# A change to a kernel

A Trainium2 kernel in Tile. Each change is traced through the code before it is run; then its result is given, and at the end why.

## The inputs

From the reference program:

~~~python
kernel_name = 'mk_audio_tower_d1_tok_aud1d512_400009'
~~~

The reference program's inputs, by name, type and shape:

~~~text
x: float32 [32, 160000]
L0_attn_W_Q: float32 [8, 512, 64]
L0_attn_W_K: float32 [8, 512, 64]
L0_attn_W_V: float32 [8, 512, 64]
L0_attn_W_G: float32 [512, 512]
L0_attn_W_O: float32 [512, 512]
L0_attn_gn_weight: float32 [512]
L0_attn_gn_bias: float32 [512]
L0_ffn_W: float32 [256, 512]
L0_ffn_B_param: float32 [256, 512]
L0_ffn_attn_cos: float32 [256, 512]
L0_ffn_attn_sin: float32 [256, 512]
L0_ffn_proj_cos_w: float32 [512, 256]
L0_ffn_proj_sin_w: float32 [512, 256]
~~~

## The kernel

This version passes the check below. Parts that the changes do not touch are left out, as marked.

~~~python
import heapq
import math
from contextlib import ExitStack
import numpy as np
import concourse.bass as bass
import concourse.tile as tile
from concourse import mybir
from concourse._compat import with_exitstack
from concourse.masks import make_identity
F32 = mybir.dt.float32
I32 = mybir.dt.int32
I16 = mybir.dt.int16
AF = mybir.ActivationFunctionType
ALU = mybir.AluOpType
AX = mybir.AxisListType
PSUM = bass.MemoryType.PSUM
DRAM = bass.MemoryType.DRAM
P = 128
HOP = 512
H, DH = 8, 64
NF = 256
LUT = 4096
NC4 = HOP // P
EPS = 1e-5
SHARE = dict(rows=5.0, copy=2.5, norm=11.0, turn=0.7, rotary=4.2, scores=6.4, exps=1.5, head=3.5,
             pair=0.8, gate=3.5, silu=0.8, group=7.0, affine=5.0)
TIMES = dict(rows=3, copy=5, norm=2, turn=4, rotary=4, scores=4, exps=1, head=8, pair=4, gate=1,
             silu=1, group=1, affine=1)
WHOLE = sum(SHARE[k] * TIMES[k] for k in SHARE)
RING = 8
UNITS = 32
SLOT = 24
STARTS = (0, 4, 7, 9, 11, 13, 15, 17, 19, 21, 23, 25, 27, 29, 32, 35)
NT = 3
TWO_PI32 = float(np.float32(2.0 * np.pi))
ANG = TWO_PI32 / LUT
PI32 = TWO_PI32 / 2.0
TO_IDX = float(np.float32(LUT / (2.0 * np.pi)))
RSQRT_SEED = 0x5F3759DF
DMA_NS = 500.0
class Plan:
    WAIT = 300.0
    LAND = 2500.0
    OWN = 0.8
    def __init__(self):
        self.ops = []
        self.other = {}
    def add(self, key, eng, dur, fn, r=(), w=(), other=None):
        if other:
            self.other[len(self.ops)] = other
        self.ops.append((key, eng, dur, fn, tuple(r), tuple(w)))
    def named(self, name):
        return {x for o in self.ops for x in (*o[4], *o[5]) if x[0] == name}
    def lend(self, t, e, at, free, ready, coming):
        if ready["ACT"] or free["ACT"] > t or (coming["ACT"] and coming["ACT"][0][0] <= t):
            return None
        while coming["DVE"] and coming["DVE"][0][0] <= t:
            _, i = heapq.heappop(coming["DVE"])
            heapq.heappush(ready["DVE"], (self.ops[i][0], i))
        for o in sorted(ready["DVE"])[int(free["DVE"] <= t):]:
            if o[1] in self.other:
                start = max(free["ACT"], at[o[1]])
                if coming["ACT"] and coming["ACT"][0][0] < start + self.OWN * self.other[o[1]][0]:
                    continue
                ready["DVE"].remove(o)
                heapq.heapify(ready["DVE"])
                return o[1], start
        return None
    def emit(self):
        ops = self.ops
        after = [[] for _ in ops]
        count = [0] * len(ops)
        writer, readers = {}, {}
        for i, (_, _, _, _, r, w) in enumerate(ops):
            before = set()
            for x in r:
# ... lines 77 to 83 left out
            for b in before:
                after[b].append(i)
            count[i] = len(before)
            for x in r:
                readers.setdefault(x, []).append(i)
            for x in w:
                writer[x] = i
                readers[x] = []
        at = [0.0] * len(ops)
        free, ready, coming = {}, {}, {}
        for _, eng, _, _, _, _ in ops:
            free.setdefault(eng, 0.0)
            ready.setdefault(eng, [])
            coming.setdefault(eng, [])
        for i, n in enumerate(count):
            if n == 0:
                heapq.heappush(coming[ops[i][1]], (0.0, i))
        left = len(ops)
        while left:
            best = None
            for e in free:
                if ready[e]:
                    t = free[e]
                elif coming[e]:
                    t = max(free[e], coming[e][0][0])
                else:
                    continue
                if best is None or t < best[0]:
                    best = (t, e)
            t, e = best
            lent = self.lend(t, e, at, free, ready, coming)
            if lent:
                i, t = lent
                e = "ACT"
                dur, fn = self.other[i]
            else:
                while coming[e] and coming[e][0][0] <= t:
                    _, i = heapq.heappop(coming[e])
                    heapq.heappush(ready[e], (ops[i][0], i))
# ... lines 123 to 125 left out
            free[e] = t + dur
            end = t + dur + (self.LAND if e == "SP" else 0.0)
            left -= 1
            for j in after[i]:
                same = ops[j][1] == e and e != "SP"
                at[j] = max(at[j], end + (0.0 if same else self.WAIT))
                count[j] -= 1
                if count[j] == 0:
                    heapq.heappush(coming[ops[j][1]], (at[j], j))
        return max(free.values())
@with_exitstack
def tile_audio_tower(ctx: ExitStack, tc: tile.TileContext, t: dict, out: bass.AP):
    nc = tc.nc
    n_seq, S = t["frames"].shape[0], t["frames"].shape[3]
    STEP = (S - 1) // NT
    N = S - STEP * (NT - 1)
    assert STEP + 1 == N <= P
    ROW0 = [i * STEP for i in range(NT)]
    N_RING = 2
    N_X, N_IX, N_TRIG, N_HOT, N_PA = 2, 5, 2, 4, 4
    const = ctx.enter_context(tc.tile_pool(name="const", bufs=1))
    psum = ctx.enter_context(tc.tile_pool(name="psum", bufs=1, space=PSUM))
    dram = ctx.enter_context(tc.tile_pool(name="dram", bufs=1, space=DRAM))
    ident = const.tile([P, P], F32, name="ident")
    make_identity(nc, ident)
    xT_d = dram.tile([P, NC4, n_seq * S], F32, name="xT_d")
    sums_d = dram.tile([NF // UNITS, 2, n_seq, UNITS, S], F32, name="sums_d")
    f_d = dram.tile([NF // UNITS, P, 2, NC4, UNITS], F32, name="f_d")
    wv_d = dram.tile([NC4, P, HOP], F32, name="wv_d")
    h_d = dram.tile([n_seq, S, HOP], F32, name="h_d")
    class Buffers:
        def __init__(self, name, pool, psum):
# ... lines 158 to 161 left out
            def sb(key, *shape):
                return pool.tile([P, *shape], F32, name=f"{name}_{key}")
            self.ring = [sb(f"ring{i}", HOP) for i in range(N_RING)]
            self.u = sb("u", NC4, S)
            self.dec = [
# ... lines 167 to 174 left out
            self.prob = sb("prob", H, NT, S)
            wide = self.prob.rearrange("p a b s -> p (a b s)")
            self.wide = wide
            self.table, self.turn = (
                wide[:, a * NT * S : a * NT * S + 4 * S].rearrange("p (i s) -> p i s", s=S)
                for a in (H - 4, H - 2))
            self.raw = wide[:, H * NT * S - 2 * S :].rearrange("p (i s) -> p i s", s=S)
            self.room = self.probs[:3]
            self.hres = wide[:, : NT * HOP].rearrange("p (i d) -> p i d", d=HOP)
            self.sqT = wide[:, : NC4 * S].rearrange("p (c s) -> p c s", s=S)
            k = NC4 * S
            self.rT = wide[:H, k : k + S]
            self.of_head = wide[:, k + S : k + S + NC4 * H].rearrange("p (c h) -> p c h", h=H)
            k += S + NC4 * H
            self.head_w = wide[:H, k : k + NC4 * P].rearrange("p (c d) -> p c d", d=P)
            self.mx = [sb(f"mx{i}", 2) for i in range(2)]
            for key in ("sm", "gv", "gr", "gu"):
                setattr(self, key, sb(key, NT, H))
            self.st = sb("st", NT, nc.vector.BN_STATS_DIM)
            self.mv = sb("mv", NT, 2)
            for key in ("lv", "lr", "lu"):
                setattr(self, key, sb(key, NT))
            self.W = psum.tile([P, 4, 512], F32, name=f"{name}_W")
        def k(self, key, *i):
            return (self.name, key, *i)
        def banks(self, *i):
            return [self.k("W", x) for x in i]
        def every(self, key, n):
            return [self.k(key, x) for x in range(n)]
        def load(self, plan, key, src, r=()):
            i = self.n_ring % N_RING
            self.n_ring += 1
            plan.add(key, "SP", DMA_NS, lambda: nc.sync.dma_start(self.ring[i], src), r,
                     (self.k("ring", i),))
            return i
    def copy(plan, key, eng, n, dst, src, r, w):
        if eng == "ACT":
            plan.add(key, eng, 220 + 0.833 * n, lambda: nc.scalar.copy(dst, src), r, w)
        else:
            plan.add(key, eng, 160 + 1.042 * n, lambda: nc.vector.tensor_copy(dst, src), r, w,
                     (220 + 0.833 * n, lambda: nc.scalar.copy(dst, src)))
    def rsqrt(plan, key, val, r, u, kv, kr, ku, early):
        def seed():
            nc.vector.tensor_scalar(
                u.bitcast(I32), val.bitcast(I32), 1, None, ALU.logical_shift_right
            )
            nc.vector.tensor_scalar(
                r.bitcast(I32), u.bitcast(I32), -1.0, float(RSQRT_SEED), ALU.mult, ALU.add
            )
        def newton():
            for _ in range(3):
                nc.vector.scalar_tensor_tensor(u, r, -0.5, r, ALU.mult, ALU.mult)
                nc.vector.tensor_tensor(u, u, val, ALU.mult)
                nc.vector.scalar_tensor_tensor(r, u, 1.5, r, ALU.add, ALU.mult)
        def patient():
            for _ in range(3):
                nc.gpsimd.tensor_tensor(u, r, r, ALU.mult)
                nc.gpsimd.tensor_tensor(u, u, val, ALU.mult)
                nc.gpsimd.tensor_scalar(u, u, -0.5, 1.5, ALU.mult, ALU.add)
                nc.gpsimd.tensor_tensor(r, r, u, ALU.mult)
# ... lines 235 to 237 left out
        else:
            plan.add(key, "POOL", 13000, patient, (kv,), (kr, ku))
    def layernorm(plan, key, x, early):
        for i in range(NT):
            def stats(i=i):
                nc.vector.bn_stats(x.st[:N, i, :], x.h[:N, i, :])
                nc.vector.bn_aggr(x.mv[:N, i, :], x.st[:N, i, :])
# ... lines 245 to 261 left out
    def transposed(plan, key, x):
        for c in range(NC4):
            def go(c=c):
                for i in range(NT):
                    nc.tensor.transpose(
                        x.W[:, c, ROW0[i] : ROW0[i] + N], x.h[:N, i, c * P : (c + 1) * P],
                        ident[:N, :N],
                    )
            plan.add(key, "PE", 400, go, x.rows_of, x.banks(c))
    def rows(plan, key, x, lhsT, src, r, order=range(NT), src_r=(), banks=(0, 1, 2)):
        for c in range(NC4):
            k = x.load(plan, key, src[c], src_r)
            for to, i in zip(banks, order):
                plan.add(
                    key, "PE", 970,
                    lambda c=c, i=i, k=k, to=to: nc.tensor.matmul(
                        x.W[:N, to, :], lhsT[:, c, ROW0[i] : ROW0[i] + N], x.ring[k],
                        start=(c == 0), stop=(c == NC4 - 1)
                    ),
                    (*r, x.k("ring", k)), x.banks(to),
                )
    def columns(plan, key, x, bank, src):
        k = x.load(plan, key, src)
        w = x.ring[k].rearrange("p (c n) -> p c n", n=P)
        for c in range(NC4):
            plan.add(
                key, "PE", 600,
                lambda c=c: nc.tensor.matmul(x.W[:, bank, :S], w[:, c, :], x.xnT[:, c, :],
                                             start=(c == 0), stop=(c == NC4 - 1)),
                (x.k("xnT"), x.k("ring", k)), x.banks(bank),
            )
    def attention(plan, keys, sq, x, eng, swap_m=None):
        done = [0.0]
        def step(stage=None):
            if stage:
                done[0] += SHARE[stage]
            return keys(done[0] / WHOLE)
        def residual(key, load):
            for i in range(NT):
                f0 = 1 if i and not load else 0
                d, s = h_d[sq, ROW0[i] + f0 : ROW0[i] + N, :], x.h[f0:N, i, :]
                if load:
                    plan.add(key, "SP", DMA_NS, lambda d=d, s=s: nc.sync.dma_start(s, d),
                             (("h_d", sq),), x.rows_of)
                else:
                    plan.add(key, "SP", DMA_NS, lambda d=d, s=s: nc.sync.dma_start(d, s),
                             x.rows_of, (("h_d", sq),))
        hs, probs, room, us = x.rows_of, x.probs, x.room, x.every("u", 2)
# ... lines 310 to 346 left out
        def scores(g):
            key = step("scores")
            qk, kq = x.qk[g % 2], x.k("u", g % 2)
            for i in range(NT):
                b = (g * NT + i) % 2 * 2
                m, km = x.mx[(g * NT + i) % 2], x.k("mx", (g * NT + i) % 2)
                def go(i=i, b=b):
                    for a in range(2):
                        nc.tensor.matmul(
                            x.W[:N, b + a, :S], qk[a * DH : a * DH + DH, 0, ROW0[i] : ROW0[i] + N],
                            qk[a * DH : a * DH + DH, 1, :], start=True, stop=True)
# ... lines 358 to 372 left out
        key = step("exps")
        for a0 in (0, H // 2):
            def exps(a0=a0):
                if eng == "DVE":
                    nc.scalar.activation(x.prob[:N, a0 : a0 + H // 2], x.prob[:N, a0 : a0 + H // 2],
                                         AF.Exp)
                for a in range(a0, a0 + H // 2):
                    for i in range(NT if eng == "ACT" else 0):
                        nc.scalar.activation(x.prob[:N, a, i, :], x.prob[:N, a, i, :], AF.Exp,
                                             accum_out=x.sm[:N, i, a : a + 1])
                if a0:
                    nc.scalar.activation(x.lu[:1, 0:1], x.lu[:1, 0:1], AF.Silu)
# ... lines 385 to 394 left out
        for hd in range(H):
# ... lines 396 to 400 left out
            for jj in range(NT):
                j = NT - 1 - jj
                def go(a=a, jj=jj, j=j):
                    for i in range(NT):
                        nc.tensor.transpose(
                            x.W[:N, jj, ROW0[i] : ROW0[i] + N],
                            x.prob[:N, a, i, ROW0[j] : ROW0[j] + N], ident[:N, :N],
                        )
                plan.add(key, "PE", 400, go, (probs[a],), x.banks(jj))
            def decayed(a=a, d=d):
                window = x.dec[d][:N].rearrange("p (a s) -> p a s", a=1)
                w3 = bass.AP(
                    tensor=window.tensor, offset=window.offset,
                    ap=[list(window.ap[0]), [STEP, NT], [1, S]],
                )
                nc.vector.tensor_tensor(x.prob[:N, a], x.W[:N, :NT, :S], w3, ALU.mult)
# ... lines 417 to 420 left out
            for jj in range(NT):
                def go(g=hd // 2, jj=jj):
                    for b in range(2):
                        nc.tensor.matmul(
                            x.W[b * DH : (b + 1) * DH, 3, :S],
                            x.v[:N, jj, g, b * DH : (b + 1) * DH],
                            x.prob[:N, 2 * g + b, jj, :], start=(jj == 0), stop=(jj == NT - 1))
# ... lines 428 to 431 left out
        key = step("gate")
# ... lines 433 to 437 left out
        key = step("group")
        def tables():
            nc.sync.dma_start(x.of_head, t["of_head"])
            nc.sync.dma_start(x.head_w, t["head_w"])
# ... lines 442 to 449 left out
            def sums(i=i):
                for c in range(NC4):
                    nc.tensor.matmul(x.W[:N, 0, i * H : (i + 1) * H],
                                     x.sqT[:, c, ROW0[i] : ROW0[i] + N], x.of_head[:, c, :],
                                     start=(c == 0), stop=(c == NC4 - 1))
            plan.add(key, "PE", 820, sums, room, x.banks(0))
        def variance():
            f = lambda tl: tl[:N].rearrange("p i h -> p (i h)")
            nc.vector.scalar_tensor_tensor(f(x.gv), f(x.sm), EPS, f(x.sm), ALU.mult, ALU.mult)
            nc.vector.scalar_tensor_tensor(
                f(x.gv), x.W[:N, 0, : NT * H], 1.0 / DH, f(x.gv), ALU.mult, ALU.add)
# ... lines 461 to 463 left out
        def factors():
            for i in range(NT):
                nc.tensor.transpose(x.W[:H, 1, ROW0[i] : ROW0[i] + N], x.gr[:N, i, :], ident[:N, :N])
        plan.add(step("turn"), "PE", 400, factors, (x.k("gr"),), x.banks(1))
        plan.add(step(), "DVE", 500,
                 lambda: nc.vector.tensor_copy(x.rT, x.W[:H, 1, :S]), x.banks(1), (room[1],))
        key = step("turn")
        for c in range(NC4):
            plan.add(key, "PE", 610,
                     lambda c=c: nc.tensor.matmul(x.W[:, c, :S], x.head_w[:, c, :], x.rT,
                                                  start=True, stop=True),
                     room[1:], x.banks(c))
        key = step("affine")
        plan.add(key, "DVE", 1460,
                 lambda: nc.vector.tensor_tensor(x.sqT, x.yT, x.W[:, :, :S], ALU.mult),
                 (*hs, *x.banks(0, 1, 2, 3)), room[:2])
        residual(step(), True)
        for c in range(NC4):
            plan.add(key, "DVE", 530,
                     lambda c=c: nc.vector.scalar_tensor_tensor(
                         x.u[:, c, :], x.sqT[:, c, :], gnb[:, c : c + 1], x.u[:, c, :],
                         ALU.add, ALU.mult),
                     room[:2], us)
        rows(plan, step("rows"), x, x.u, t["wo"], us)
        plan.add(step("copy"), "DVE", 1760,
                 lambda: nc.vector.tensor_tensor(x.h[:N], x.h[:N], W3, ALU.add),
                 x.banks(0, 1, 2), hs)
        residual(step(), False)
        layernorm(plan, step("norm"), x, swap_m is not None)
        transposed(plan, step("turn"), x)
        key = step("copy")
        copy(plan, key, eng, NC4 * S, x.u, x.W[:, :, :S], x.banks(0, 1, 2, 3), us)
        plan.add(key, "SP", DMA_NS,
                 lambda: nc.sync.dma_start(xT_d[:, :, sq * S : (sq + 1) * S], x.u),
                 us, (("xT_d", sq),))
    def output(plan, key, sq, x, second=False):
        room, hs, sums, us = x.room, x.rows_of, x.u, x.every("u", 2)
        hres, h, order = x.hres, x.h, (0, 1, 2)
        if second:
            wide = x.wide[:, 3 * NT * S : 3 * NT * S + 2 * NT * HOP]
            hres, h = (wide[:, i * NT * HOP : (i + 1) * NT * HOP].rearrange("p (i d) -> p i d", d=HOP)
                       for i in range(2))
            sums, us, room, hs, order = x.xnT, [x.k("xnT")], x.probs[3:5], x.probs[4:7], (3, 0, 1)
        plan.add(key, "SP", 1, lambda: None, (), us)
        for b in range(NF // UNITS):
            m, r0 = b * UNITS // P, b * UNITS % P
            plan.add(key, "SP", DMA_NS,
                     lambda m=m, r0=r0, b=b: nc.sync.dma_start(
                         sums[r0 : r0 + UNITS, 2 * m : 2 * m + 2, :],
                         sums_d[b, :, sq].rearrange("k n s -> n k s")),
                     (("sums_d", sq, b), *us), (x.k("sums", sq, b),))
        for i in range(NT):
            plan.add(
                key, "SP", DMA_NS,
                lambda i=i: nc.sync.dma_start(
                    hres[:N, i, :], h_d[sq, ROW0[i] : ROW0[i] + N, :]),
                (("h_d", sq),), room,
            )
        rows(plan, key, x, sums, t["proj"],
             (*us, *(x.k("sums", sq, b) for b in range(NF // UNITS))), banks=order)
        for j, n in ((0, 3),) if not second else ((0, 1), (1, 2)):
            plan.add(key, "ACT", 220 + 427 * n,
                     lambda j=j, n=n: nc.scalar.activation(
                         h[:N, j : j + n], x.W[:N, order[j] : order[j] + n, :], AF.Silu),
                     x.banks(*order[j : j + n]), hs)
        plan.add(key, "DVE", 1760,
                 lambda: nc.vector.tensor_tensor(h[:N], h[:N], hres[:N], ALU.add),
                 room, hs)
        for i in range(NT):
            f0 = 1 if i else 0
            plan.add(
                key, "SP", DMA_NS,
                lambda i=i, f0=f0: nc.sync.dma_start(
                    out[sq, ROW0[i] + f0 : ROW0[i] + N, :], h[f0:N, i, :]),
                hs, (("out", sq, i),),
            )
    pools = {}
    now = {}
    used = {}
    def new(name, i, shape, dt=F32, bufs=1, pool="work"):
        now[name, i] = pools[pool].tile(shape, dt, tag=name, name=name, bufs=bufs)
        return now[name, i]
    def place(name, bufs):
        used[name] = used.get(name, -1) + 1
        return used[name] % bufs
    def every(i):
        return [("ix", i, z) for z in range(SLOT)]
    def ffn_round(plan, k0, blk, ring):
        r, sq0 = 2 * len(ring), 2 * ring[0]
        n_p = SLOT // r
        n_banks = -(-r // 4)
        todo = [(n, c) for c in range(NC4) for n in range(UNITS)]
        slots = [todo[i : i + n_p] for i in range(0, len(todo), n_p)]
        banks, hot, xs, fs = {}, {}, {}, {}
        key = k0
        for parts in slots:
            first, last = parts is slots[0], parts is slots[-1]
            E = len(parts) * r * S
            for c in dict.fromkeys(c for n, c in parts):
                if c not in xs:
                    y, fz = xs[c], fs[c] = place("xT", N_X), place("f", N_X)
                    plan.add(key - 10, "SP", DMA_NS,
                             lambda c=c, fz=fz: nc.sync.dma_start(
                                 new("f", fz, [P, 2, UNITS], bufs=N_X), f_d[blk, :, :, c, :]),
                             ("f_d",), (("f", fz),))
                    plan.add(key - 10, "SP", DMA_NS,
                             lambda c=c, y=y: nc.sync.dma_start(
                                 new("xT", y, [P, RING * S], bufs=N_X)[:, : r * S],
                                 xT_d[:, c, sq0 * S : (sq0 + r) * S]),
                             [("xT_d", sq0 + b) for b in range(r)], (("xT", y),))
            for n, c in dict.fromkeys((n // 4 * 4, c) for n, c in parts):
                if (n, c) not in hot:
                    z = hot[n, c] = place("hot", N_HOT)
                    plan.add(key - 4, "SP", DMA_NS,
                             lambda n=n, c=c, z=z: nc.sync.dma_start(
                                 new("hot", z, [P, 4, 2, 32], bufs=N_HOT),
                                 t["hot"][:, c, blk * UNITS + n : blk * UNITS + n + 4]),
                             (), (("hot", z),))
            x = [place("ix", N_IX) for _ in range(2)]
            for pt, (n, c) in enumerate(parts):
                def index(x=x, pt=pt, n=n, y=xs[c], fz=fs[c]):
                    f = now["f", fz]
                    nc.vector.tensor_scalar(
                        ix[:, x[0], pt * r * S : (pt + 1) * r * S],
                        now["xT", y][:, : r * S],
                        f[:, 0, n : n + 1], f[:, 1, n : n + 1], ALU.mult, ALU.add)
                def index_act(x=x, pt=pt, n=n, y=xs[c], fz=fs[c]):
                    f = now["f", fz]
                    nc.scalar.activation(
                        ix[:, x[0], pt * r * S : (pt + 1) * r * S],
                        now["xT", y][:, : r * S], AF.Identity,
                        bias=f[:, 1, n : n + 1], scale=f[:, 0, n : n + 1])
                plan.add(key, "DVE", 276 + 0.521 * r * S, index,
                         (("f", fs[c]), ("xT", xs[c])), (("ix", x[0], pt),),
                         (220 + 0.833 * r * S, index_act))
            def quarter(x=x, E=E):
                nc.vector.tensor_scalar(
                    ix[:, x[1], :E], ix[:, x[0], :E], float(LUT // 4), None, ALU.add)
            plan.add(key, "DVE", 170 + 0.26 * E, quarter, every(x[0]), every(x[1]))
            def mask(x=x, E=E):
                for i in ([slice(x[0], x[1] + 1)] if x[0] < x[1] else [slice(i, i + 1) for i in x]):
                    nc.vector.tensor_scalar(ix[:, i, :E], ix[:, i, :E], LUT - 1, LUT // 2,
                                            ALU.bitwise_and, ALU.bitwise_xor)
            plan.add(key, "DVE", 170 + 0.26 * 2 * E, mask, (), [*every(x[0]), *every(x[1])])
            for k in (1, 0):
                w = place("trig", N_TRIG)
                def sines(k=k, x=x, w=w, E=E):
                    tl = new("trig", w, [P, SLOT * S], bufs=N_TRIG)
                    nc.scalar.activation(tl[:, :E], ix[:, x[1 - k], :E], AF.Sin,
                                         bias=-PI32, scale=ANG)
                plan.add(key, "ACT", 104 + 0.8333 * E, sines, every(x[1 - k]), (("trig", w),))
                if first:
                    banks[k] = [place("pa", N_PA) for _ in range(n_banks)]
                def go(k=k, w=w, parts=parts, first=first):
                    if first:
                        for p in banks[k]:
                            new("pa", p, [P, 512], bufs=N_PA, pool="bank")
                    for nc2 in dict.fromkeys((n // 2, c) for n, c in parts):
                        for bk, p in enumerate(banks[k]):
                            alone = r - 4 * bk == 2
                            for pt, (n, c) in enumerate(parts):
                                u = n % 2
                                for b in range(min(4, r - 4 * bk) if (n // 2, c) == nc2 else 0):
                                    g = b + 2 * u if alone else b
                                    s0 = (pt * r + 4 * bk + b) * S
                                    nc.tensor.matmul(
                                        now["pa", p][g * 32 : g * 32 + 32, :S],
                                        now["hot", hot[n // 4 * 4, c]][:, n % 4, k, :],
                                        now["trig", w][:, s0 : s0 + S],
                                        start=(n - u == 0 and c == 0 and (alone or u == 0)),
                                        stop=(n - u == UNITS - 2 and c == NC4 - 1
                                              and (alone or u == 1)),
                                    )
                plan.add(key - 1, "PE", 150 * len(parts) * r, go,
                         (("trig", w), *(("hot", hot[n // 4 * 4, c]) for n, c in parts)),
                         [("pa", p) for p in banks[k]])
                key += len(parts) * r / SLOT
                if not last:
                    continue
                m, r0 = blk * UNITS // P, blk * UNITS % P
                for bk, p in enumerate(banks[k]):
                    plan.add(key, "DVE", 490,
                             lambda p=p: nc.vector.tensor_copy(
                                 new("part", 0, [P, S]), now["pa", p][:, :S]),
                             (("pa", p),), ("part",))
                    def store(k=k, bk=bk):
                        part, sq = now["part", 0], sq0 + 4 * bk
                        if r - 4 * bk >= 4:
                            nc.sync.dma_start(
                                sums_d[blk, k, sq : sq + 4].rearrange("q n s -> (q n) s"), part)
                            return
                        for g in range(4):
                            b, u = g % 2, g // 2
                            nc.sync.dma_start(sums_d[blk, k, sq + b, u::2],
                                              part[g * 32 + u : g * 32 + 32 : 2, :])
                    plan.add(key, "SP", DMA_NS * (1 if r - 4 * bk >= 4 else 4), store, ("part",),
                             [("sums_d", sq0 + 4 * bk + b, blk) for b in range(min(4, r - 4 * bk))])
    def load(key, *shape):
        tl = const.tile([P, *shape], F32, name=key)
        nc.sync.dma_start(tl, t[key])
        return tl
    gnb = load("gnb", NC4)
    def affine(plan, key, x):
        both = x.wide[:, : 2 * NC4 * NF]
        whole = x.wide[:, 2 * NC4 * NF : 3 * NC4 * NF].bitcast(I32)
        fs, fb = both[:, : NC4 * NF], both[:, NC4 * NF :]
        wf = x.xnT.rearrange("p c s -> p (c s)")[:, : NC4 * NF]
        probs = x.probs[:4]
        def fetch():
            for tl, key in ((fs, "fw"), (fb, "fb")):
                nc.sync.dma_start(tl.rearrange("p (c n) -> p c n", n=NF), t[key])
        plan.add(key, "SP", 2 * DMA_NS, fetch, (), probs)
        plan.add(key, "ACT", 1100, lambda: nc.scalar.activation(fs, fs, AF.Abs), (), probs)
        def go():
            nc.vector.tensor_scalar(fs, fs, 1.0, None, ALU.add)
            nc.vector.reciprocal(fs, fs)
            nc.vector.tensor_scalar(fs, fs, TO_IDX, None, ALU.mult)
            nc.vector.tensor_scalar(fb, fb, TO_IDX, None, ALU.mult)
            nc.vector.tensor_copy(whole, fb)
            nc.vector.tensor_copy(wf, whole)
            nc.vector.tensor_tensor(fb, fb, wf, ALU.subtract)
            nc.vector.tensor_scalar(whole, whole, LUT - 1, None, ALU.bitwise_and)
            nc.vector.tensor_copy(wf, whole)
            nc.vector.tensor_tensor(fb, fb, wf, ALU.add)
        plan.add(key, "DVE", 14000, go, (), [x.k("xnT"), *probs])
        def store():
            b4 = both.rearrange("p (k c n) -> p k c n", k=2, n=NF)
            for blk in range(NF // UNITS):
                nc.sync.dma_start(f_d[blk], b4[:, :, :, blk * UNITS : (blk + 1) * UNITS])
        plan.add(key, "SP", NF // UNITS * DMA_NS, store, probs, ("f_d",))
    def centre(plan, key, x):
        wide = x.wide
        w = wide[:, : NC4 * HOP].rearrange("p (c d) -> p c d", d=HOP)
        w3 = wide[:, : NC4 * HOP].rearrange("p (n e) -> p n e", e=DH)
        m = wide[:, NC4 * HOP : NC4 * HOP + NC4 * H]
        probs = x.room
        def fetch():
            for c in range(NC4):
                nc.sync.dma_start(w[:, c, :], t["wv"][c])
        plan.add(key, "SP", NC4 * DMA_NS, fetch, (), probs)
        def go():
            nc.vector.tensor_reduce(m, w3, AX.X, ALU.add)
            nc.vector.tensor_scalar(m, m, 1.0 / DH, None, ALU.mult)
            nc.vector.tensor_tensor(
                w3, w3, m.unsqueeze(2).to_broadcast((P, NC4 * H, DH)), ALU.subtract)
        plan.add(key, "DVE", 5000, go, (), probs)
        def store():
            for c in range(NC4):
                nc.sync.dma_start(wv_d[c], w[:, c, :])
        plan.add(key, "SP", NC4 * DMA_NS, store, probs, ("wv_d",))
    plan = Plan()
    A = Buffers("a", const, psum)
    affine(plan, -999.9, A)
    inner = ExitStack()
    early = inner.enter_context(tc.tile_pool(name="early", bufs=1))
    swap_m = early.tile([P, P], F32, name="swap_m")
    for i in range(2):
        nc.vector.tensor_copy(swap_m[:, i::2], ident[:, 1 - i :: 2])
    B = Buffers("b", early,
                inner.enter_context(tc.tile_pool(name="early_psum", bufs=1, space=PSUM)))
    centre(plan, -999.93, B)
    for b in range(2):
        attention(plan, lambda x: -1000.0 + x, b, (A, B)[b], "ACT", swap_m)
    ix = None
    def swap():
        nonlocal ix
        inner.close()
        pools["work"] = ctx.enter_context(tc.tile_pool(name="work", bufs=1))
        pools["bank"] = ctx.enter_context(tc.tile_pool(name="bank", bufs=1, space=PSUM))
        ix = pools["work"].tile([P, N_IX, SLOT * S], I16, name="ix")
    plan.add(-9.0, "SP", 1, swap, (), [
        *plan.named("b"), *((z, y) for z in ("xT", "f") for y in range(N_X)), "part",
        *(("hot", z) for z in range(N_HOT)), *(z for i in range(N_IX) for z in every(i))])
    life = NF // UNITS
    n_rounds = STARTS[-1] + life
    rings, key_of = [], [0.0]
    for rd in range(n_rounds):
        rings.append([p for p, st in enumerate(STARTS) if st <= rd < st + life])
        key_of.append(key_of[-1] + 2.0 * UNITS * NC4 * 2 * len(rings[-1]) / SLOT)
    times, p, k = [], 1, 0.0
    while p < len(STARTS):
        due = [(key_of[STARTS[q]] - (8.0 if q > 1 else 12.0) - k) / (q - p + 1) for q in range(p, len(STARTS))]
        for _ in range(int(np.argmin(due)) + 1):
            times += [k, k + min(due) / 2]
            k += min(due)
            p += 1
    times.append(k)
    events = []
    for rd in range(n_rounds):
        events.append((key_of[rd], 3, lambda rd=rd: ffn_round(plan, key_of[rd], rd % life, rings[rd])))
    shift = [0.0] * len(times)
    for p, st in enumerate(STARTS):
        for b in range(2):
            k = key_of[st + life] + 3 + b
            after = [i for i, y in enumerate(times[:-1]) if y >= k]
            if after:
                k = times[after[0]] + shift[after[0]]
                shift[after[0]] += 7.5
            events.append((k, 0, lambda k=k, sq=2 * p + b, second=b == 1 and not after: output(
                plan, k, sq, A, second)))
    for i in range(len(times) - 1):
        k, e = times[i] + shift[i], times[i + 1]
        narrow = len(rings[int(np.searchsorted(key_of, k, "right")) - 1]) <= 1
        events.append((k, 1, lambda k=k, e=e, i=i, narrow=narrow: attention(
            plan, lambda x: k + (e - k) * x, 2 + i, A, "ACT" if narrow else "DVE")))
    for _, _, go in sorted(events, key=lambda y: y[:2]):
        go()
    with tc.manual_schedule():
        plan.emit()
def _constants(S):
    f = np.float32
    k = np.arange(HOP)[:, None].astype(np.float64)
    tt = np.arange(HOP)[None, :].astype(np.float64)
    d = np.cos(np.pi * (2.0 * tt + 1.0) * k / (2.0 * HOP))
    scale = np.full((HOP, 1), np.sqrt(2.0 / HOP))
# ... lines 779 to 790 left out
    for val in (cos, sin):
        for z in (zeta, (f(1.0) / zeta).astype(f)):
            both.append(np.tile(np.repeat(val * z, 2, axis=-1).T, (2, 1)))
# ... lines 794 to 797 left out
    step = np.arange(H, dtype=f) / f(H - 1)
# ... lines 799 to 809 left out
def _features(w):
    return np.ascontiguousarray(w.reshape(-1, P, w.shape[-1]).transpose(1, 0, 2))
def _rows(w):
    return np.ascontiguousarray(w.reshape(-1, P, w.shape[-1]))
def _columns(w):
    return np.ascontiguousarray(
        w.reshape(NC4, P, NC4, P).transpose(2, 1, 0, 3)
    ).reshape(NC4, P, HOP)
def _layout(x, W_Q, W_K, W_V, W_G, W_O, gn_weight, gn_bias, W, B_param, attn_cos, attn_sin, pc, psn):
    nb, length = x.shape
    pad = HOP - length % HOP
    S = (length + pad) // HOP
    fr = np.pad(x, ((0, 0), (0, pad))).reshape(nb, S, NC4, P)
    a = {"frames": np.ascontiguousarray(fr.transpose(0, 3, 2, 1))}
    def heads(w):
        return w.transpose(1, 0, 2).reshape(HOP, H * DH)
    a["wq"], a["wk"], a["wg"] = _columns(heads(W_Q)), _columns(heads(W_K)), _columns(W_G)
    a["wq_s"], a["wk_s"] = (
        _columns(heads(w).reshape(HOP, -1, 2)[:, :, ::-1].reshape(HOP, -1)) for w in (W_Q, W_K))
    a["wv"], a["wo"] = _rows(heads(W_V)), _rows(W_O)
    a["head_w"] = np.zeros((H, NC4, P), np.float32)
    d = np.arange(HOP)
    a["head_w"][d // DH, d // P, d % P] = gn_weight
    a["gnb"] = np.ascontiguousarray(gn_bias.reshape(NC4, P).T)
    a["fw"], a["fb"] = _features(W.T), _features(B_param.T)
    n = np.arange(NF)
    att = np.stack([_features(attn_cos.T), _features(attn_sin.T)], 2)
    hot = np.zeros((P, NC4, NF, 2, 32), np.float32)
    hot[:, :, n, :, n % 32] = att.transpose(3, 0, 1, 2)
    a["hot"] = hot
    pr = np.stack([pc.T.reshape(-1, P, HOP), psn.T.reshape(-1, P, HOP)], 1)
    a["proj"] = np.ascontiguousarray(pr.reshape(-1, P, HOP))
    a.update(_constants(S))
    return a, S
_ARGS = [
    "x", "L0_attn_W_Q", "L0_attn_W_K", "L0_attn_W_V", "L0_attn_W_G", "L0_attn_W_O",
    "L0_attn_gn_weight", "L0_attn_gn_bias", "L0_ffn_W", "L0_ffn_B_param",
    "L0_ffn_attn_cos", "L0_ffn_attn_sin", "L0_ffn_proj_cos_w", "L0_ffn_proj_sin_w",
]
def kernel(**inputs):
    import concourse.bacc as bacc
    from concourse.bass_utils import run_bass_kernel_spmd
    arrays, S = _layout(*(np.asarray(inputs[k]) for k in _ARGS))
    nb = np.asarray(inputs["x"]).shape[0]
    nc = bacc.Bacc("TRN2", target_bir_lowering=False, num_devices=1)
    aps = {
        k: nc.dram_tensor(f"in_{k}", a.shape, mybir.dt.from_np(a.dtype), kind="ExternalInput").ap()
        for k, a in arrays.items()
    }
    out = nc.dram_tensor("out", (nb, S, HOP), F32, kind="ExternalOutput").ap()
    with tile.TileContext(nc) as tc:
        tile_audio_tower(tc, aps, out)
    r = run_bass_kernel_spmd(nc, [{f"in_{k}": a for k, a in arrays.items()}], core_ids=[0])
    return r.results[0]["out"]
~~~

## The check

Each version is built for the chip and then run in the instruction-level simulator with its race detector on. The run must end, and the outputs must be finite and agree with the reference within bounds. A version can fail by a data race, a semaphore race, a deadlock, NaN or inf, wrong values, a read of memory that it has not written, or a refusal by the build. The simulator fills memory that was never written with NaN and refuses most reads of bytes that still belong to an earlier tile. Tile gives a tile its slot at its first write; tiles of one tag take their slots in the order in which the code first writes them, while other ready work may be reordered; a deadlock over slots is found when the kernel is built.

## Change 1, to the kernel above

~~~diff
--- before.py
+++ after.py
@@ -30,7 +30,9 @@
 RING = 8
 UNITS = 32
 SLOT = 24
-STARTS = (0, 4, 7, 9, 11, 13, 15, 17, 19, 21, 23, 25, 27, 29, 32, 35)
+STARTS = (0, 2, 5, 7, 9, 10, 11, 12, 13, 14, 15, 16, 17, 18, 19, 20, 21, 22, 23, 24, 25, 26, 27, 28,
+          29, 30, 31, 32, 33, 34, 35, 36)
+FROM, TO, LEAD, NARROW = -900.0, -899.0, 8.0, 2
 NT = 3
 TWO_PI32 = float(np.float32(2.0 * np.pi))
 ANG = TWO_PI32 / LUT
@@ -549,17 +551,29 @@
     def every(i):
         return [("ix", i, z) for z in range(SLOT)]
     def ffn_round(plan, k0, blk, ring):
-        r, sq0 = 2 * len(ring), 2 * ring[0]
-        n_p = SLOT // r
+        r, sq0 = len(ring), ring[0]
         n_banks = -(-r // 4)
-        todo = [(n, c) for c in range(NC4) for n in range(UNITS)]
-        slots = [todo[i : i + n_p] for i in range(0, len(todo), n_p)]
+        inside = [min(4, r - 4 * bk) for bk in range(n_banks)]
+        spread = {1: 4, 2: 2, 3: 1, 4: 1}
+        slots, room = [[]], SLOT
+        for c in range(NC4):
+            for n in range(UNITS):
+                b0 = 0
+                while b0 < r:
+                    if not room:
+                        slots.append([])
+                        room = SLOT
+                    nb = min(room, r - b0)
+                    slots[-1].append((n, c, b0, nb, SLOT - room))
+                    b0 += nb
+                    room -= nb
         banks, hot, xs, fs = {}, {}, {}, {}
         key = k0
         for parts in slots:
             first, last = parts is slots[0], parts is slots[-1]
-            E = len(parts) * r * S
-            for c in dict.fromkeys(c for n, c in parts):
+            L = sum(o[3] for o in parts)
+            E = L * S
+            for c in dict.fromkeys(o[1] for o in parts):
                 if c not in xs:
                     y, fz = xs[c], fs[c] = place("xT", N_X), place("f", N_X)
                     plan.add(key - 10, "SP", DMA_NS,
@@ -570,8 +584,8 @@
                              lambda c=c, y=y: nc.sync.dma_start(
                                  new("xT", y, [P, RING * S], bufs=N_X)[:, : r * S],
                                  xT_d[:, c, sq0 * S : (sq0 + r) * S]),
-                             [("xT_d", sq0 + b) for b in range(r)], (("xT", y),))
-            for n, c in dict.fromkeys((n // 4 * 4, c) for n, c in parts):
+                             [("xT_d", sq) for sq in ring], (("xT", y),))
+            for n, c in dict.fromkeys((o[0] // 4 * 4, o[1]) for o in parts):
                 if (n, c) not in hot:
                     z = hot[n, c] = place("hot", N_HOT)
                     plan.add(key - 4, "SP", DMA_NS,
@@ -580,31 +594,31 @@
                                  t["hot"][:, c, blk * UNITS + n : blk * UNITS + n + 4]),
                              (), (("hot", z),))
             x = [place("ix", N_IX) for _ in range(2)]
-            for pt, (n, c) in enumerate(parts):
-                def index(x=x, pt=pt, n=n, y=xs[c], fz=fs[c]):
+            for n, c, b0, nb, at in parts:
+                def index(x=x, n=n, b0=b0, nb=nb, at=at, y=xs[c], fz=fs[c]):
                     f = now["f", fz]
                     nc.vector.tensor_scalar(
-                        ix[:, x[0], pt * r * S : (pt + 1) * r * S],
-                        now["xT", y][:, : r * S],
+                        ix[:, x[0], at * S : (at + nb) * S],
+                        now["xT", y][:, b0 * S : (b0 + nb) * S],
                         f[:, 0, n : n + 1], f[:, 1, n : n + 1], ALU.mult, ALU.add)
-                def index_act(x=x, pt=pt, n=n, y=xs[c], fz=fs[c]):
+                def index_act(x=x, n=n, b0=b0, nb=nb, at=at, y=xs[c], fz=fs[c]):
                     f = now["f", fz]
                     nc.scalar.activation(
-                        ix[:, x[0], pt * r * S : (pt + 1) * r * S],
-                        now["xT", y][:, : r * S], AF.Identity,
+                        ix[:, x[0], at * S : (at + nb) * S],
+                        now["xT", y][:, b0 * S : (b0 + nb) * S], AF.Identity,
                         bias=f[:, 1, n : n + 1], scale=f[:, 0, n : n + 1])
-                plan.add(key, "DVE", 276 + 0.521 * r * S, index,
-                         (("f", fs[c]), ("xT", xs[c])), (("ix", x[0], pt),),
-                         (220 + 0.833 * r * S, index_act))
+                plan.add(key, "DVE", 276 + 0.521 * nb * S, index,
+                         (("f", fs[c]), ("xT", xs[c])), (("ix", x[0], at),),
+                         (220 + 0.833 * nb * S, index_act))
             def quarter(x=x, E=E):
                 nc.vector.tensor_scalar(
                     ix[:, x[1], :E], ix[:, x[0], :E], float(LUT // 4), None, ALU.add)
-            plan.add(key, "DVE", 170 + 0.26 * E, quarter, every(x[0]), every(x[1]))
+            plan.add(key, "DVE", 165 + 0.26 * E, quarter, every(x[0]), every(x[1]))
             def mask(x=x, E=E):
                 for i in ([slice(x[0], x[1] + 1)] if x[0] < x[1] else [slice(i, i + 1) for i in x]):
                     nc.vector.tensor_scalar(ix[:, i, :E], ix[:, i, :E], LUT - 1, LUT // 2,
                                             ALU.bitwise_and, ALU.bitwise_xor)
-            plan.add(key, "DVE", 170 + 0.26 * 2 * E, mask, (), [*every(x[0]), *every(x[1])])
+            plan.add(key, "DVE", 165 + 0.26 * 2 * E, mask, (), [*every(x[0]), *every(x[1])])
             for k in (1, 0):
                 w = place("trig", N_TRIG)
                 def sines(k=k, x=x, w=w, E=E):
@@ -618,46 +632,48 @@
                     if first:
                         for p in banks[k]:
                             new("pa", p, [P, 512], bufs=N_PA, pool="bank")
-                    for nc2 in dict.fromkeys((n // 2, c) for n, c in parts):
+                    step = 4 if 1 in inside else 2
+                    for blk4 in dict.fromkeys((n // step, c) for n, c, *_ in parts):
                         for bk, p in enumerate(banks[k]):
-                            alone = r - 4 * bk == 2
-                            for pt, (n, c) in enumerate(parts):
-                                u = n % 2
-                                for b in range(min(4, r - 4 * bk) if (n // 2, c) == nc2 else 0):
-                                    g = b + 2 * u if alone else b
-                                    s0 = (pt * r + 4 * bk + b) * S
+                            wide = spread[inside[bk]]
+                            for n, c, b0, nb, at in parts:
+                                if (n // step, c) != blk4:
+                                    continue
+                                for b in range(max(b0, 4 * bk), min(b0 + nb, 4 * bk + inside[bk])):
+                                    g = b - 4 * bk + inside[bk] * (n % wide)
+                                    s0 = (at + b - b0) * S
                                     nc.tensor.matmul(
                                         now["pa", p][g * 32 : g * 32 + 32, :S],
                                         now["hot", hot[n // 4 * 4, c]][:, n % 4, k, :],
                                         now["trig", w][:, s0 : s0 + S],
-                                        start=(n - u == 0 and c == 0 and (alone or u == 0)),
-                                        stop=(n - u == UNITS - 2 and c == NC4 - 1
-                                              and (alone or u == 1)),
+                                        start=(n < wide and c == 0),
+                                        stop=(n >= UNITS - wide and c == NC4 - 1),
                                     )
-                plan.add(key - 1, "PE", 150 * len(parts) * r, go,
-                         (("trig", w), *(("hot", hot[n // 4 * 4, c]) for n, c in parts)),
+                plan.add(key - 1, "PE", 150 * L, go,
+                         (("trig", w), *(("hot", hot[o[0] // 4 * 4, o[1]]) for o in parts)),
                          [("pa", p) for p in banks[k]])
-                key += len(parts) * r / SLOT
+                key += L / SLOT
                 if not last:
                     continue
-                m, r0 = blk * UNITS // P, blk * UNITS % P
                 for bk, p in enumerate(banks[k]):
+                    q, sq = inside[bk], sq0 + 4 * bk
                     plan.add(key, "DVE", 490,
                              lambda p=p: nc.vector.tensor_copy(
                                  new("part", 0, [P, S]), now["pa", p][:, :S]),
                              (("pa", p),), ("part",))
-                    def store(k=k, bk=bk):
-                        part, sq = now["part", 0], sq0 + 4 * bk
-                        if r - 4 * bk >= 4:
+                    def store(k=k, q=q, sq=sq):
+                        part, wide = now["part", 0], spread[q]
+                        if wide == 1:
                             nc.sync.dma_start(
-                                sums_d[blk, k, sq : sq + 4].rearrange("q n s -> (q n) s"), part)
+                                sums_d[blk, k, sq : sq + q].rearrange("q n s -> (q n) s"),
+                                part[: q * 32])
                             return
                         for g in range(4):
-                            b, u = g % 2, g // 2
-                            nc.sync.dma_start(sums_d[blk, k, sq + b, u::2],
-                                              part[g * 32 + u : g * 32 + 32 : 2, :])
-                    plan.add(key, "SP", DMA_NS * (1 if r - 4 * bk >= 4 else 4), store, ("part",),
-                             [("sums_d", sq0 + 4 * bk + b, blk) for b in range(min(4, r - 4 * bk))])
+                            b, u = g % q, g // q
+                            nc.sync.dma_start(sums_d[blk, k, sq + b, u::wide],
+                                              part[g * 32 + u : g * 32 + 32 : wide, :])
+                    plan.add(key, "SP", DMA_NS * (4 if spread[q] > 1 else 1), store, ("part",),
+                             [("sums_d", sq + b, blk) for b in range(q)])
     def load(key, *shape):
         tl = const.tile([P, *shape], F32, name=key)
         nc.sync.dma_start(tl, t[key])
@@ -712,18 +728,16 @@
                 nc.sync.dma_start(wv_d[c], w[:, c, :])
         plan.add(key, "SP", NC4 * DMA_NS, store, probs, ("wv_d",))
     plan = Plan()
-    A = Buffers("a", const, psum)
-    affine(plan, -999.9, A)
-    inner = ExitStack()
-    early = inner.enter_context(tc.tile_pool(name="early", bufs=1))
-    swap_m = early.tile([P, P], F32, name="swap_m")
+    swap_m = const.tile([P, P], F32, name="swap_m")
     for i in range(2):
         nc.vector.tensor_copy(swap_m[:, i::2], ident[:, 1 - i :: 2])
-    B = Buffers("b", early,
+    inner = ExitStack()
+    A = Buffers("a", const, psum)
+    B = Buffers("b", inner.enter_context(tc.tile_pool(name="early", bufs=1)),
                 inner.enter_context(tc.tile_pool(name="early_psum", bufs=1, space=PSUM)))
+    affine(plan, -999.9, A)
     centre(plan, -999.93, B)
-    for b in range(2):
-        attention(plan, lambda x: -1000.0 + x, b, (A, B)[b], "ACT", swap_m)
+    attention(plan, lambda x: -1000.0 + x, 0, B, "ACT", swap_m)
     ix = None
     def swap():
         nonlocal ix
@@ -731,20 +745,21 @@
         pools["work"] = ctx.enter_context(tc.tile_pool(name="work", bufs=1))
         pools["bank"] = ctx.enter_context(tc.tile_pool(name="bank", bufs=1, space=PSUM))
         ix = pools["work"].tile([P, N_IX, SLOT * S], I16, name="ix")
-    plan.add(-9.0, "SP", 1, swap, (), [
+    plan.add(-99.0, "SP", 1, swap, (), [
         *plan.named("b"), *((z, y) for z in ("xT", "f") for y in range(N_X)), "part",
         *(("hot", z) for z in range(N_HOT)), *(z for i in range(N_IX) for z in every(i))])
+    attention(plan, lambda x: FROM + (TO - FROM) * x, 1, A, "ACT", swap_m)
     life = NF // UNITS
     n_rounds = STARTS[-1] + life
     rings, key_of = [], [0.0]
     for rd in range(n_rounds):
-        rings.append([p for p, st in enumerate(STARTS) if st <= rd < st + life])
-        key_of.append(key_of[-1] + 2.0 * UNITS * NC4 * 2 * len(rings[-1]) / SLOT)
-    times, p, k = [], 1, 0.0
-    while p < len(STARTS):
-        due = [(key_of[STARTS[q]] - (8.0 if q > 1 else 12.0) - k) / (q - p + 1) for q in range(p, len(STARTS))]
+        rings.append([q for q, st in enumerate(STARTS) if st <= rd < st + life])
+        key_of.append(key_of[-1] + 2.0 * UNITS * NC4 * len(rings[-1]) / SLOT)
+    times, p, k = [], 2, max(TO, 0.0)
+    while p < n_seq:
+        due = [(key_of[STARTS[q]] - LEAD - k) / (q - p + 1) for q in range(p, n_seq)]
         for _ in range(int(np.argmin(due)) + 1):
-            times += [k, k + min(due) / 2]
+            times.append(k)
             k += min(due)
             p += 1
     times.append(k)
@@ -752,18 +767,18 @@
     for rd in range(n_rounds):
         events.append((key_of[rd], 3, lambda rd=rd: ffn_round(plan, key_of[rd], rd % life, rings[rd])))
     shift = [0.0] * len(times)
-    for p, st in enumerate(STARTS):
-        for b in range(2):
-            k = key_of[st + life] + 3 + b
-            after = [i for i, y in enumerate(times[:-1]) if y >= k]
-            if after:
-                k = times[after[0]] + shift[after[0]]
-                shift[after[0]] += 7.5
-            events.append((k, 0, lambda k=k, sq=2 * p + b, second=b == 1 and not after: output(
-                plan, k, sq, A, second)))
+    for q, st in enumerate(STARTS):
+        b = int(q > 0 and STARTS[q - 1] == st)
+        k = key_of[st + life] + 3 + b
+        after = [i for i, y in enumerate(times[:-1]) if y >= k]
+        if after:
+            k = times[after[0]] + shift[after[0]]
+            shift[after[0]] += 7.5
+        events.append((k, 0, lambda k=k, q=q, second=b == 1 and not after: output(
+            plan, k, q, A, second)))
     for i in range(len(times) - 1):
         k, e = times[i] + shift[i], times[i + 1]
-        narrow = len(rings[int(np.searchsorted(key_of, k, "right")) - 1]) <= 1
+        narrow = len(rings[int(np.searchsorted(key_of, k, "right")) - 1]) <= NARROW
         events.append((k, 1, lambda k=k, e=e, i=i, narrow=narrow: attention(
             plan, lambda x: k + (e - k) * x, 2 + i, A, "ACT" if narrow else "DVE")))
     for _, _, go in sorted(events, key=lambda y: y[:2]):
@@ -851,7 +866,8 @@
     from concourse.bass_utils import run_bass_kernel_spmd
     arrays, S = _layout(*(np.asarray(inputs[k]) for k in _ARGS))
     nb = np.asarray(inputs["x"]).shape[0]
-    nc = bacc.Bacc("TRN2", target_bir_lowering=False, num_devices=1)
+    nc = bacc.Bacc("TRN2", target_bir_lowering=False, num_devices=1,
+                   dynamic_dma_scratch_size=1024)
     aps = {
         k: nc.dram_tensor(f"in_{k}", a.shape, mybir.dt.from_np(a.dtype), kind="ExternalInput").ap()
         for k, a in arrays.items()
~~~

### Trace

**Step 1. The diff in order.**
- Constants: `STARTS` grows from 16 pair entries to 32 single-sequence entries. `FROM, TO, LEAD, NARROW` are new.
- `ffn_round` head: `r` is now `len(ring)` and may be odd. `inside` and `spread` are new. Slots hold tuples `(n, c, b0, nb, at)` and may split a unit's sequences.
- Loads: the xT dependencies run over `ring`, and the hot tiles are keyed by `(n // 4 * 4, c)`. The tags xT, f and hot keep their buffer counts.
- - `index`, `index_act`: the slices become `at * S : (at + nb) * S` of `ix`.
- `go`: the quadrant is `g = b - 4 * bk + inside[bk] * (n % wide)`, with new `start` and `stop`.
- Evacuation: the copy into `part` is unchanged. `store` now has three cases.
- Setup: `swap_m` moves to `const`. Only sequence 0 uses B, and sequence 1 uses A after `swap` is added to the plan.
- Timetable: `times` has one entry per sequence, and so do the outputs.
- `Bacc`: `dynamic_dma_scratch_size=1024`.

**Step 2. Rings per round.** `life` = 256/32 = 8.
- Rounds 0 and 1 have ring [0], so r=1.
- Rounds 2 to 4 have [0,1], r=2.
- Rounds 5 and 6 have [0,1,2], r=3.
- Rounds 7 and 8: round 7 has [0,1,2,3], and round 8 drops sequence 0 (0+8) and has [1,2,3], r=3.
- Round 16 has starts 9..16, which gives r=8.
- Round 43 has only sequence 31, r=1.

The ring is contiguous, so `sq0 = ring[0]` is sound. The maximum is 8 and `n_banks` is at most 2. Two k values take 4 pa slots, which equals `N_PA`. `RING * S` covers xT.

**Step 3. Do the split slots cover everything?** With r=5, a slot gets four full units (20 positions) and then nb=4 of the fifth unit at `at`=20. The next slot begins with b0=4, nb=1, at=0. `s0 = (at + b - b0) * S` gives 0 for b=4, which matches the index slice. The last slot at r=1 has 128 - 5·24 = 8 entries and E = 8·S. Every column that `sines` reads is written by index or quarter. This closes.

**Step 4. Does each quadrant start and stop correctly?**
- r=1: wide=4 and g = n%4. n=0..3 at c=0 start quadrants 0..3, and n=28..31 at c=3 stop them.
- r=2: g = b + 2(n%2). n=0 and n=1 start all four.
- r=4: g=b, and n=0 starts them.

The Trainium skill's PSUM page says that `first_mm` clears bits per bank and per 32-partition quadrant written, so separate quadrants of one bank do not disturb one another. With inside=[4,1], as at r=5, `step=4` regroups the loop but keeps n order within a quadrant. This closes.

**Step 5. What does inside=3 write?** `spread[3]` is 1, so n % 1 = 0 and g = b, which takes only 0, 1 and 2. The output slices are partitions 0..31, 32..63 and 64..95. In round 5, `new("pa", p, [P, 512], ...)` makes a new tile, and no matmul in the round writes its partitions 96..127. A matmul output of 32 columns covers exactly one quadrant, so nothing spills into the fourth.

**Step 6. Who reads that tile?** The evacuation is
`nc.vector.tensor_copy(new("part", 0, [P, S]), now["pa", p][:, :S])`.
It takes all 128 partitions whatever `inside` is. In the old code r was even, so a bank held 2 or 4 sequences. With 2, `b + 2 * u` filled all four quadrants, and with 4, b did. The new 1, 2 and 4 cases fill all four as well, but 3 does not. `store` trims with `part[: q * 32]` and so discards rows 96..127 afterwards, but the copy has already read them. Round 5 reuses pa slots that earlier rounds filled, two per round over four slots. Partitions 96..127 of that bank therefore hold bytes of an earlier pa tile, and the new tile never takes them by a write. The read is one of another tile's data. It happens in rounds 5, 6 and 8, and in later rounds for the second bank when r=7. No schedule avoids it.

**Step 7. Do the hot buffers suffice at r=1?** The first slot of round 0 has 24 units, n=0..23 at c=0. The distinct `n // 4 * 4` values are 0, 4, 8, 12, 16 and 20, six tiles. `place("hot", N_HOT)` with N_HOT=4 gives z = 0,1,2,3,0,1. All six loads enter the plan before `go`, which resolves `now["hot", hot[0, 0]]` when it is emitted. The load for n=16 writes the same plan name `("hot", 0)`, and `go` comes after it. So n=0..3 would use the tile of n=16..19, and n=4..7 that of n=20..23. Their one-hot columns sit at 16..23, so coefficients land in wrong rows. At r=2 a slot has 12 units, three tiles, as before. This is a second certain fault. It gives finite wrong values, which only the comparison at the end reveals.

**Step 8. Does the setup move break anything?** `swap_m` is now in `const`, so it survives `inner.close()`, and sequence 1's attention on A may use it late. `swap` writes `plan.named("b")`, evaluated after B's centre and attention were added, so B's instructions are all emitted before the close. `wv_d` and `f_d` are stored through plan keys. The part of emit that gathers `before` is left out.

**Step 9. Timetable.** `times` starts at 0 with p=2. key_of[5] = 2·10.67 + 3·21.33 = 85.3, so sequence 2 is due at 77.3 at the latest. Its event sorts before round 5, and `xT_d` has a writer. The loop ends at p=32, which gives 30 attentions, sequences 2..31. Every `st` is distinct, so `second` is always false and `output` uses its first form. This closes.

**Step 10. Space and operands.** SBUF growth is 512 bytes per partition for `swap_m`, against a smaller DMA scratch. The printed DMAs are all issued on `nc.sync`, which is not the queue whose descriptors use the scratch. The stores with `u::wide` and `part[... : wide, :]` step partitions in dim 0 only. For q=1, `g % 1` = 0 and u = g cover all four residues, 8 rows each.

**Step 11. Weighing.** Two faults are certain: the read of partitions 96..127 of a three-sequence pa tile, and the hot tiles rebound at r=1. The hot fault comes earlier in the program but stops nothing. The copy's read is refused when round 5 is evacuated, before any output is compared. The forecast is a read of memory that still holds another tile's data, with wrong values behind it.

Verdict before the run: it reads memory that it has not written, or goes out of bounds (chance of passing: 3 in 100).

### Result

The version read memory that it had not written, or went out of bounds.

~~~text
RuntimeError: Attempt to read data for psum tensor pa_5194 (id: 13) accessed memory that's potentially conflicting with
  - pa_3300 (line 546, id: 9)
~~~

## Trying a fix

Step 6 found it: `pa_5194` is a three-sequence bank, and its unwritten fourth quadrant still belongs to `pa_3300`, created at line 546 in `new`. The evacuation must copy written quadrants only. Step 7's hot overwrite needs one-sequence slots capped at four tiles, costing no SBUF.

~~~diff
--- before.py
+++ after.py
@@ -556,5 +556,6 @@
         inside = [min(4, r - 4 * bk) for bk in range(n_banks)]
         spread = {1: 4, 2: 2, 3: 1, 4: 1}
-        slots, room = [[]], SLOT
+        span = min(SLOT, 4 * N_HOT * r)
+        slots, room = [[]], span
         for c in range(NC4):
             for n in range(UNITS):
@@ -563,7 +564,7 @@
                     if not room:
                         slots.append([])
-                        room = SLOT
+                        room = span
                     nb = min(room, r - b0)
-                    slots[-1].append((n, c, b0, nb, SLOT - room))
+                    slots[-1].append((n, c, b0, nb, span - room))
                     b0 += nb
                     room -= nb
@@ -659,6 +660,6 @@
                     q, sq = inside[bk], sq0 + 4 * bk
                     plan.add(key, "DVE", 490,
-                             lambda p=p: nc.vector.tensor_copy(
-                                 new("part", 0, [P, S]), now["pa", p][:, :S]),
+                             lambda p=p, full=32 * q * spread[q]: nc.vector.tensor_copy(
+                                 new("part", 0, [P, S])[:full], now["pa", p][:full, :S]),
                              (("pa", p),), ("part",))
                     def store(k=k, q=q, sq=sq):
~~~

The copy takes 96 rows for three sequences and 128 otherwise, exactly what `store` uses. At r=1 a slot now holds 16 units, so four hot tiles fit `N_HOT`; larger rings keep 24 positions. No tile grows. The remaining risk is a changed emission order in the one-sequence rounds, or a later fault hidden by the early stop, perhaps in the new timetable. Both weigh less than the two faults closed. Chance of passing: 82 in 100.

The patched version passed the check.

The patched version passed; it was not run on a chip. For the check, the 96-row copy cures the read. The 16-unit cap was never tested alone. It gives up 24-unit slots at r=1: eight slots, not six. "Needs one-sequence slots capped" is too strong: six hot buffers, if SBUF has room for two more, would also give every tile of a slot its own. "Exactly what `store` uses" holds for three or four sequences; for one or two it stores 32 or 64 rows.

## Why change 1 failed

The deciding rule is the checker's stated refusal to read bytes that still belong to an earlier tile; it counts the rows an instruction reads, not those stored later. Even `r` protected these lines before: banks of two or four sequences filled all four quadrants. On a chip the output would not suffer from this read, since `part[: q * 32]` drops the extra rows.

On a chip. Only the checker objects to this; by the code and the pages no harm to the result on a chip follows (not run).

The trace in hindsight. The forecast was right on the failure reported, and steps 5 and 6 decided it. Step 6 leaves round 41 unnamed: it also has three sequences, [29, 30, 31].

Step 7's second fault follows from the printed code as long as `emit` keeps the order of the planned operations, but its wrong values were not seen in a run: the refusal came first, and the patched version closes both at once. Steps 7 and 8 rest in part on the left-out lines of `emit`, for the order of the planned operations. The pass shows that the setup of step 8 works in the patched version; it does not test step 7 alone.

To carry over. When a change lets a group size take new values, recompute for each value which PSUM quadrants the matmuls write and compare that with the rows the evacuation reads, even if a later store discards some. For the smallest group, also count the tiles one slot needs against the tag's buffers.
